# A change to a kernel

A Trainium2 kernel in raw Bass. Each change is traced through the code before it is run; then its result is given, and at the end why.

## The inputs

The reference program's inputs, by name, type and shape:

~~~text
r_price: float32 [2048]
r_x_cat: int32 [26, 2048]
L0_rec_emb_tables: float32 [26, 12500, 64]
L0_rec_Wp: float32 [1, 64]
L0_rec_bp: float32 [64]
L0_rec_W1: float32 [64, 128]
L0_rec_b1: float32 [128]
L0_rec_W2: float32 [128, 64]
L0_rec_b2: float32 [64]
L0_rec_Wt1: float32 [415, 256]
L0_rec_bt1: float32 [256]
L0_rec_Wt2: float32 [256, 1]
L0_rec_bt2: float32 [1]
~~~

## The kernel

This version passes the check below.

~~~python
from contextlib import ExitStack
import concourse.bass as bass
from concourse import mybir
FIELDS, VOCAB, BATCH, D = 26, 12500, 2048, 64
BM1, BM2, TM1 = 128, 64, 256
P = 128
TILES = BATCH // P
SLOTS = FIELDS + 1
PAD = 32
QUAD = 32
GROUP = P // QUAD
HALF = P // 2
UNITS = 2
UNIT = HALF // UNITS
GROUPS = HALF // GROUP
ROUNDS = 4
RG = GROUPS // ROUNDS
SLABS = -(-SLOTS // GROUP)
BANK = 512
CHUNKS = [(0, 8), (8, 16), (16, 24), (24, 26)]
WARM = {TILES - 2: (0, 12, 4, 1, 1), TILES - 1: (0, 7, 3, 1, 1)}
TO_GRAM, TO_TOP = 4, 5
NPAIR = SLOTS * (SLOTS - 1) // 2
WP, BP, B1, B2, BT1, WT2, BT2 = 0, 1, 2, 3, 4, 6, 8
CONSTS = 9
def rec_kernel(nc, price, x_cat, table, consts, w1, w2, wt1_pairs, wt1_dense, out):
    fp32, i32, u32 = mybir.dt.float32, mybir.dt.int32, mybir.dt.uint32
    ALU, ACT = mybir.AluOpType, mybir.ActivationFunctionType
    with ExitStack() as ctx:
        def sb(name, shape, dt=fp32):
            return ctx.enter_context(nc.sbuf_tensor(name, shape, dt))
        def pb(name, shape):
            return ctx.enter_context(nc.psum_tensor(name, shape, fp32))
        def sem(name):
            return ctx.enter_context(nc.semaphore(name))
        raw_idx = sb("raw_idx", [P, TILES * FIELDS], i32)
        field_base = sb("field_base", [P, FIELDS], i32)
        last_base = sb("last_base", [P, FIELDS], i32)
        wrap = sb("wrap", [P, TILES * FIELDS])
        wrapped = sb("wrapped", [P, TILES * FIELDS])
        clamped = sb("clamped", [P, TILES * FIELDS])
        row_idx = sb("row_idx", [P, (TILES + 1) * FIELDS])
        tile_idx = sb("tile_idx", [P, FIELDS], u32)
        gathered = sb("gathered", [P, FIELDS * D])
        feats = sb("feats", [P, HALF, PAD])
        gram = sb("gram", [P, SLABS * P])
        ident = sb("ident", [P, P])
        price_bc = sb("price_bc", [P, BATCH])
        dense = sb("dense", [D, P])
        hidden = sb("hidden", [BM1, P])
        dense_out = sb("dense_out", [BM2, P])
        top = sb("top", [P, 2 * P])
        scores = sb("scores", [1, BATCH])
        consts_sb = sb("consts_sb", [P, CONSTS])
        w1_sb, w2_sb = sb("w1_sb", [D, BM1]), sb("w2_sb", [BM1, BM2])
        wt1p_sb, wt1d_sb = sb("wt1p_sb", [P, SLABS * TM1]), sb("wt1d_sb", [BM2, TM1])
        def const(col, part=slice(0, P)):
            return consts_sb[part, col:col + 1]
        ps_gram = [pb(f"ps_gram{i}", [P, 2 * BANK]) for i in range(2)]
        ps_trans = [pb(f"ps_trans{i}", [P, BANK]) for i in range(2)]
        ps_mlp = [pb(f"ps_mlp{i}", [P, BANK]) for i in range(2)]
        ps_top = [ps_mlp[m][:, 0:P] for m in range(2)]
        ps_hidden = ps_mlp[0][:, P:2 * P]
        ps_dense_out = ps_mlp[0][0:BM2, 2 * P:3 * P]
        ps_score = ps_mlp[1][0:1, P:2 * P]
        first_idx_loaded = sem("first_idx_loaded")
        idx_loaded = sem("idx_loaded")
        base_made = sem("base_made")
        idx_step = sem("idx_step")
        rows_made = sem("rows_made")
        small_loaded = sem("small_loaded")
        price_loaded = sem("price_loaded")
        pairs_loaded = sem("pairs_loaded")
        ident_zeroed = sem("ident_zeroed")
        ident_made = sem("ident_made")
        feats_zeroed = sem("feats_zeroed")
        tile_idx_set = [sem(f"tile_idx_set{c}") for c in range(len(CHUNKS))]
        chunk_gathered = [sem(f"chunk_gathered{c}") for c in range(len(CHUNKS))]
        chunk_transposed = [sem(f"chunk_transposed{c}") for c in range(len(CHUNKS))]
        trans_evac_dve = sem("trans_evac_dve")
        trans_evac_act = sem("trans_evac_act")
        dense_made = sem("dense_made")
        dense_slot_set = sem("dense_slot_set")
        hidden_summed = sem("hidden_summed")
        hidden_made = sem("hidden_made")
        dense_out_summed = sem("dense_out_summed")
        dense_out_made = sem("dense_out_made")
        gram_done = sem("gram_done")
        gram_evac_dve = sem("gram_evac_dve")
        gram_evac_act = sem("gram_evac_act")
        top_summed = [sem(f"top_summed{m}") for m in range(2)]
        top_made = sem("top_made")
        score_summed = sem("score_summed")
        score_stored = sem("score_stored")
        out_written = sem("out_written")
        rows = table.rearrange("f v d -> (f v) d")
        NC = len(CHUNKS)
        gram_to = gram[:, :].rearrange("p (j h g s) -> p h g j s", j=SLABS, h=2, g=GROUPS, s=GROUP)
        gram_from = [ps[:, :].rearrange("p (h g s j c) -> p h g s j c", h=2, g=RG, s=GROUP, j=PAD // GROUP, c=GROUP)
                     for ps in ps_gram]
        def evacuate_gram(copy, r, quads):
            last = None
            for s in quads:
                for c in range(GROUP):
                    last = copy(gram_to[QUAD * c:QUAD * (c + 1), :, RG * r:RG * (r + 1), :, s],
                                gram_from[r % 2][QUAD * s:QUAD * (s + 1), :, :, s, 0:SLABS, c])
            return last
        def evacuate_chunk(copy, c, q):
            f0, f1 = CHUNKS[c]
            n = (f1 - f0) // 2
            src = ps_trans[c % 2][:, 0:n * P].rearrange("p (k h b) -> p h b k", k=n, h=2)
            for h in range(2):
                last = copy(feats[D * h:D * (h + 1), :, 1 + f0 + q:f1 + q:2], src[D * q:D * (q + 1), h, :, :])
            return last
        def evacuate_unit_chunk(copy, c, kk):
            f0, f1 = CHUNKS[c]
            src = ps_trans[c % 2][:, :].rearrange("p (m q h b) -> p m q h b", m=BANK // P, q=2, h=2)
            for u in range(UNITS):
                slots = [s for s in range(f0 + kk, f1, 2) if s // (FIELDS // 2) == u]
                if not slots:
                    continue
                m0, n, f = (slots[0] - f0) // 2, len(slots), 1 + 2 * (slots[0] % (FIELDS // 2))
                for h in range(2):
                    dst = feats[D * h:D * (h + 1), UNIT * u:UNIT * (u + 1), f:f + 4 * n]
                    dst = dst.rearrange("p b (m r) -> p m r b", r=4)[:, :, 0:2, :]
                    last = copy(dst, src[D * kk:D * (kk + 1), m0:m0 + n, :, h, :])
            return last
        block = ctx.enter_context(nc.Block())
        @block.sync
        def _(sp):
            sp.dma_start(raw_idx[:, 0:FIELDS], x_cat[:, 0:FIELDS]).then_inc(first_idx_loaded, 16)
            sp.dma_start(raw_idx[:, FIELDS:], x_cat[:, FIELDS:]).then_inc(idx_loaded, 16)
            sp.dma_start(price_bc[:, :], price.rearrange("(o b) -> o b", o=1).to_broadcast([P, BATCH])).then_inc(price_loaded, 16)
            sp.dma_start(wt1p_sb[:, :], wt1_pairs).then_inc(pairs_loaded, 16)
            sp.wait_ge(score_stored, TILES + 1)
            sp.dma_start(out.rearrange("(o b) -> o b", o=1), scores[:, :]).then_inc(out_written, 16)
            sp.wait_ge(out_written, 16)
        @block.gpsimd
        def _(pool):
            pool.iota(field_base[:, :], pattern=[[VOCAB, FIELDS]], base=0, channel_multiplier=0).then_inc(base_made, 1)
            for q in range(2):
                pool.wait_ge(base_made, q + 1)
                pool.iota(last_base[HALF * q:HALF * (q + 1), :], pattern=[[0, UNITS], [2 * VOCAB, FIELDS // 2]],
                          base=q * VOCAB, channel_multiplier=0).then_inc(base_made, 1)
            pool.wait_ge(base_made, 3)
            pool.memset(ident[:, :], 0.0).then_inc(ident_zeroed, 1)
            pool.wait_ge(ident_zeroed, 1)
            pool.affine_select(out=ident[:, :], in_=ident[:, :], compare_op=ALU.not_equal, fill=1.0,
                               base=0, pattern=[[-1, P]], channel_multiplier=1).then_inc(ident_made, 1)
            with pool.Fori(0, TILES) as t:
                for c, (f0, f1) in enumerate(CHUNKS):
                    pool.wait_ge(tile_idx_set[c], t + 1)
                    pool.nop(nofuse=True)
                    for f in range(f0, f1):
                        pool.indirect_dma_start(out=gathered[:, f * D:(f + 1) * D], out_offset=None, in_=rows,
                                                in_offset=bass.IndirectOffsetOnAxis(ap=tile_idx[:, f:f + 1], axis=0))\
                            .then_inc(chunk_gathered[c], 16)
        @block.scalar
        def _(act):
            act.dma_start(consts_sb[:, :], consts).then_inc(small_loaded, 16)
            act.dma_start(w1_sb[:, :], w1).then_inc(small_loaded, 16)
            act.dma_start(w2_sb[:, :], w2).then_inc(small_loaded, 16)
            act.dma_start(wt1d_sb[:, :], wt1_dense).then_inc(small_loaded, 16)
            act.wait_ge(small_loaded, 16 * 4)
            act.wait_ge(price_loaded, 16)
            act.wait_ge(feats_zeroed, 1)
            act.wait_ge(rows_made, 3)
            act.sem_inc(trans_evac_act, 2)
            act.sem_inc(gram_evac_act, 2)
            act.sem_inc(score_stored, 1)
            def dense_features(dst, part, first, n, t):
                return nc.scalar.activation(dst, price_bc[part, bass.ds(t * P + first, n)], ACT.Identity,
                                            bias=const(BP, part), scale=const(WP, part))
            def odd_fields(c, t, next_indices=True, evacuate=evacuate_chunk):
                f0, f1 = CHUNKS[c]
                act.wait_ge(chunk_transposed[c], t + 1)
                if next_indices:
                    nc.scalar.copy(tile_idx[:, f0:f1], row_idx[:, bass.ds((t + 1) * FIELDS + f0, f1 - f0)])\
                        .then_inc(tile_idx_set[c], 1)
                evacuate(nc.scalar.copy, c, 1).then_inc(trans_evac_act, 1)
            def gram_round(r, t):
                act.wait_ge(gram_done, ROUNDS * t + r + 1)
                evacuate_gram(nc.scalar.copy, r, (2, 3)).then_inc(gram_evac_act, 1)
            def dense_parts(t):
                dense_features(dense[:, :], slice(0, D), 0, P, t).then_inc(dense_made, 1)
                dense_features(feats[0:D, :, 0], slice(0, D), 0, HALF, t).then_inc(dense_slot_set, 1)
                dense_features(feats[D:P, :, 0], slice(D, P), HALF, HALF, t).then_inc(dense_slot_set, 1)
            def hidden_relu(t):
                act.wait_ge(hidden_summed, t + 1)
                nc.scalar.activation(hidden[:, :], ps_hidden, ACT.Relu, bias=const(B1)).then_inc(hidden_made, 1)
            def dense_out_relu(t):
                act.wait_ge(dense_out_summed, t + 1)
                nc.scalar.activation(dense_out[:, :], ps_dense_out, ACT.Relu, bias=const(B2, slice(0, BM2)))\
                    .then_inc(dense_out_made, 1)
            def top_relu(t):
                act.wait_ge(top_summed[0], t + 1)
                nc.scalar.activation(top[:, 0:P], ps_top[0], ACT.Relu, bias=const(BT1)).then_inc(top_made, 1)
            def store_scores(t):
                act.wait_ge(score_summed, t + 1)
                nc.scalar.activation(scores[:, bass.ds(t * P, P)], ps_score, ACT.Identity,
                                     bias=const(BT2, slice(0, 1))).then_inc(score_stored, 1)
            def tile(t, first=False, next_evacuate=evacuate_chunk):
                dense_parts(t)
                odd_fields(1, t)
                hidden_relu(t)
                odd_fields(2, t)
                dense_out_relu(t)
                odd_fields(3, t)
                if not first:
                    store_scores(t - 1)
                for r in range(ROUNDS):
                    gram_round(r, t)
                odd_fields(0, t + 1, evacuate=next_evacuate)
                top_relu(t)
            odd_fields(0, 0)
            tile(0, first=True)
            with act.Fori(1, TILES - 2) as t:
                tile(t)
            tile(TILES - 2, next_evacuate=evacuate_unit_chunk)
            t = TILES - 1
            dense_parts(t)
            odd_fields(1, t, False, evacuate_unit_chunk)
            hidden_relu(t)
            dense_out_relu(t)
            store_scores(t - 1)
            for r in range(ROUNDS // 2):
                gram_round(r, t)
            odd_fields(2, t, False, evacuate_unit_chunk)
            odd_fields(3, t, False, evacuate_unit_chunk)
            for r in range(ROUNDS // 2, ROUNDS):
                gram_round(r, t)
            top_relu(t)
            store_scores(t)
        @block.vector
        def _(dve):
            steps = [0]
            def step(instruction):
                instruction.then_inc(idx_step, 1)
                steps[0] += 1
                dve.wait_ge(idx_step, steps[0])
            def clamp(a, b):
                step(nc.vector.tensor_scalar(wrap[:, a:b], raw_idx[:, a:b], 0.0, float(VOCAB), ALU.is_lt, ALU.mult))
                step(nc.vector.tensor_tensor(wrapped[:, a:b], wrap[:, a:b], raw_idx[:, a:b], ALU.add))
                step(nc.vector.tensor_scalar(clamped[:, a:b], wrapped[:, a:b], 0.0, float(VOCAB - 1), ALU.max, ALU.min))
            dve.wait_ge(first_idx_loaded, 16)
            clamp(0, FIELDS)
            dve.wait_ge(base_made, 3)
            for c, (f0, f1) in enumerate(CHUNKS):
                nc.vector.tensor_tensor(tile_idx[:, f0:f1], clamped[:, f0:f1], field_base[:, f0:f1], ALU.add)\
                    .then_inc(tile_idx_set[c], 1)
            dve.wait_ge(idx_loaded, 16)
            clamp(FIELDS, TILES * FIELDS)
            a, b = FIELDS, (TILES - 1) * FIELDS
            nc.vector.tensor_tensor(row_idx[:, a:b].rearrange("p (t f) -> p t f", f=FIELDS),
                                    clamped[:, a:b].rearrange("p (t f) -> p t f", f=FIELDS),
                                    field_base[:, :].rearrange("p (o f) -> p o f", o=1)
                                    .to_broadcast([P, TILES - 2, FIELDS]), ALU.add).then_inc(rows_made, 1)
            nc.vector.tensor_tensor(row_idx[:, b:b + FIELDS], clamped[:, b:b + FIELDS], last_base[:, :], ALU.add)\
                .then_inc(rows_made, 1)
            nc.vector.memset(row_idx[:, TILES * FIELDS:], 0.0).then_inc(rows_made, 1)
            nc.vector.memset(feats[:, :, :], 0.0).then_inc(feats_zeroed, 1)
            dve.wait_ge(feats_zeroed, 1)
            dve.wait_ge(small_loaded, 16 * 4)
            dve.sem_inc(trans_evac_dve, 2)
            dve.sem_inc(gram_evac_dve, 2)
            def even_fields(c, t, evacuate=evacuate_chunk):
                dve.wait_ge(chunk_transposed[c], t + 1)
                evacuate(nc.vector.tensor_copy, c, 0).then_inc(trans_evac_dve, 1)
            def gram_round(r, t):
                dve.wait_ge(gram_done, ROUNDS * t + r + 1)
                evacuate_gram(nc.vector.tensor_copy, r, (0, 1)).then_inc(gram_evac_dve, 1)
            def top_relu(t):
                dve.wait_ge(top_summed[1], t + 1)
                nc.vector.tensor_scalar(top[:, P:2 * P], ps_top[1], const(BT1 + 1), 0.0, ALU.add, ALU.max)\
                    .then_inc(top_made, 1)
            def tile(t, next_evacuate=evacuate_chunk):
                for c in range(1, NC):
                    even_fields(c, t)
                for r in range(ROUNDS):
                    gram_round(r, t)
                even_fields(0, t + 1, next_evacuate)
                top_relu(t)
            even_fields(0, 0)
            with dve.Fori(0, TILES - 2) as t:
                tile(t)
            tile(TILES - 2, evacuate_unit_chunk)
            t = TILES - 1
            even_fields(1, t, evacuate_unit_chunk)
            for r in range(ROUNDS // 2):
                gram_round(r, t)
            even_fields(2, t, evacuate_unit_chunk)
            even_fields(3, t, evacuate_unit_chunk)
            for r in range(ROUNDS // 2, ROUNDS):
                gram_round(r, t)
            top_relu(t)
        @block.tensor
        def _(pe):
            pe.wait_ge(ident_made, 1)
            pe.wait_ge(small_loaded, 16 * 4)
            pe.wait_ge(pairs_loaded, 16)
            def keep_warm(t, place, bank):
                if isinstance(t, int) and t in WARM and place > 0:
                    for _ in range(WARM[t][place - 1]):
                        nc.tensor.matmul(ps_trans[bank][:, 0:TM1], ident[:, :], wt1p_sb[:, 0:TM1], start=True, stop=True)
            def transpose_chunk(t, c):
                f0, f1 = CHUNKS[c]
                pe.wait_ge(trans_evac_dve, NC * t + c + 1)
                pe.wait_ge(trans_evac_act, NC * t + c + 1)
                keep_warm(t, c, c % 2)
                pe.wait_ge(chunk_gathered[c], 16 * (f1 - f0) * (t + 1))
                for k in range((f1 - f0) // 2):
                    f = f0 + 2 * k
                    last = nc.tensor.transpose(ps_trans[c % 2][:, k * P:(k + 1) * P],
                                               gathered[:, f * D:(f + 2) * D], ident[:, :])
                last.then_inc(chunk_transposed[c], 1)
            def hidden_layer(t):
                pe.wait_ge(dense_made, t + 1)
                nc.tensor.matmul(ps_hidden, w1_sb[:, :], dense[:, :], start=True, stop=True).then_inc(hidden_summed, 1)
            def dense_out_layer(t):
                pe.wait_ge(hidden_made, t + 1)
                nc.tensor.matmul(ps_dense_out, w2_sb[:, :], hidden[:, :], start=True, stop=True)\
                    .then_inc(dense_out_summed, 1)
            def gram_rounds(t, rounds, chunks):
                if chunks == NC and isinstance(t, int):
                    pe.wait_ge(trans_evac_dve, NC * t + NC + 1)
                    pe.wait_ge(trans_evac_act, NC * t + NC + 1)
                    keep_warm(t, TO_GRAM, 0)
                pe.wait_ge(trans_evac_dve, NC * t + chunks + 2)
                pe.wait_ge(trans_evac_act, NC * t + chunks + 2)
                pe.wait_ge(dense_slot_set, 2 * t + 2)
                for r in rounds:
                    pe.wait_ge(gram_evac_dve, ROUNDS * t + r + 1)
                    pe.wait_ge(gram_evac_act, ROUNDS * t + r + 1)
                    for g in range(RG):
                        for h in range(2):
                            at = (RG * r + g) * GROUP
                            group = feats[D * h:D * (h + 1), at:at + GROUP, :].rearrange("p s j -> p (s j)")
                            last = nc.tensor.matmul(ps_gram[r % 2][:, h * BANK + g * P:h * BANK + (g + 1) * P],
                                                    group, group, start=True, stop=True)
                    last.then_inc(gram_done, 1)
            def top_layer(t):
                for m in range(2):
                    if m == 0:
                        pe.wait_ge(dense_out_made, t + 1)
                    else:
                        pe.wait_ge(score_stored, t + 1)
                    nc.tensor.matmul(ps_top[m], wt1d_sb[:, m * P:(m + 1) * P], dense_out[:, :], start=True, stop=False)
                    if m == 0:
                        keep_warm(t, TO_TOP, 1)
                        pe.wait_ge(gram_evac_dve, ROUNDS * t + ROUNDS + 2)
                        pe.wait_ge(gram_evac_act, ROUNDS * t + ROUNDS + 2)
                    for j in range(SLABS):
                        last = nc.tensor.matmul(ps_top[m], wt1p_sb[:, j * TM1 + m * P:j * TM1 + (m + 1) * P],
                                                gram[:, j * P:(j + 1) * P], start=False, stop=(j == SLABS - 1))
                    last.then_inc(top_summed[m], 1)
            def score(t):
                pe.wait_ge(top_made, 2 * t + 2)
                for m in range(2):
                    last = nc.tensor.matmul(ps_score, const(WT2 + m), top[:, m * P:(m + 1) * P],
                                            start=(m == 0), stop=(m == 1))
                last.then_inc(score_summed, 1)
            def tile(t, first=False):
                transpose_chunk(t, 1)
                if not first:
                    score(t - 1)
                hidden_layer(t)
                transpose_chunk(t, 2)
                dense_out_layer(t)
                transpose_chunk(t, 3)
                gram_rounds(t, range(ROUNDS), NC)
                transpose_chunk(t + 1, 0)
                top_layer(t)
            transpose_chunk(0, 0)
            tile(0, first=True)
            with pe.Fori(1, TILES - 2) as t:
                tile(t)
            tile(TILES - 2)
            t = TILES - 1
            transpose_chunk(t, 1)
            score(t - 1)
            hidden_layer(t)
            dense_out_layer(t)
            gram_rounds(t, range(ROUNDS // 2), 2)
            transpose_chunk(t, 2)
            transpose_chunk(t, 3)
            gram_rounds(t, range(ROUNDS // 2, ROUNDS), NC)
            top_layer(t)
            score(t)
def pair_places():
    slot = [f + 1 for f in range(FIELDS)] + [0]
    places = []
    for a in range(SLOTS):
        for b in range(a + 1, SLOTS):
            i, j = sorted((slot[a], slot[b]))
            places.append((QUAD * (j % GROUP) + i, j // GROUP))
    return places
def kernel(**inputs):
    import numpy as _np
    import concourse.bacc as _bacc
    from concourse import mybir as _mybir
    from concourse.bass_utils import run_bass_kernel_spmd as _run
    x = {k: _np.asarray(v) for k, v in inputs.items()}
    wt1 = x["L0_rec_Wt1"]
    at = _np.array(pair_places())
    pairs = _np.zeros((P, SLABS, TM1), wt1.dtype)
    pairs[at[:, 0], at[:, 1]] = wt1[:NPAIR]
    consts = _np.zeros((P, CONSTS), wt1.dtype)
    for half in (0, D):
        consts[half:half + D, WP] = x["L0_rec_Wp"][0]
        consts[half:half + D, BP] = x["L0_rec_bp"]
    consts[:BM1, B1] = x["L0_rec_b1"]
    consts[:BM2, B2] = x["L0_rec_b2"]
    consts[:, BT1:BT1 + 2] = x["L0_rec_bt1"].reshape(2, P).T
    consts[:, WT2:WT2 + 2] = x["L0_rec_Wt2"].reshape(2, P).T
    consts[0, BT2] = x["L0_rec_bt2"][0]
    cat = x["r_x_cat"].reshape(FIELDS, TILES, P)
    idx = cat.transpose(2, 1, 0).copy()
    idx[:, -1] = cat[:, -1].reshape(FIELDS // 2, 2, 2, UNITS, UNIT).transpose(1, 2, 4, 3, 0).reshape(P, FIELDS)
    idx = idx.reshape(P, TILES * FIELDS)
    laid = {
        "price": x["r_price"],
        "x_cat": idx,
        "table": x["L0_rec_emb_tables"],
        "consts": consts,
        "w1": x["L0_rec_W1"], "w2": x["L0_rec_W2"],
        "wt1_pairs": pairs.reshape(P, SLABS * TM1), "wt1_dense": wt1[NPAIR:],
    }
    nc = _bacc.Bacc("TRN2", target_bir_lowering=False, num_devices=1)
    arrays, args = {}, []
    for name, a in laid.items():
        a = _np.ascontiguousarray(a)
        arrays[f"in_{name}"] = a
        args.append(nc.dram_tensor(f"in_{name}", a.shape, _mybir.dt.from_np(a.dtype), kind="ExternalInput").ap())
    out = nc.dram_tensor("out_0", (BATCH,), _mybir.dt.float32, kind="ExternalOutput").ap()
    rec_kernel(nc, *args, out)
    r = _run(nc, [arrays], core_ids=[0])
    return r.results[0]["out_0"]
~~~

## The check

Each version is built for the chip and then run in the instruction-level simulator with its race detector on. The run must end, and the outputs must be finite and agree with the reference within bounds. A version can fail by a data race, a semaphore race, a deadlock, NaN or inf, wrong values, a read of memory that it has not written, or a refusal by the build. The simulator fills memory that was never written with NaN and refuses most reads of bytes that still belong to an earlier tile.

## Change 1, to the kernel above

~~~diff
--- before.py
+++ after.py
@@ -10,20 +10,23 @@
 QUAD = 32
 GROUP = P // QUAD
 HALF = P // 2
-UNITS = 2
+UNITS = 4
 UNIT = HALF // UNITS
+BLOCKS = P // (2 * UNIT)
 GROUPS = HALF // GROUP
-ROUNDS = 4
+ROUNDS = UNITS
 RG = GROUPS // ROUNDS
 SLABS = -(-SLOTS // GROUP)
 BANK = 512
 CHUNKS = [(0, 8), (8, 16), (16, 24), (24, 26)]
+COMPLETE = [[u for u in range(UNITS) if (f0 if c > 1 else 0) < -(-(u + 1) * FIELDS // BLOCKS) <= f1 and c > 0]
+            for c, (f0, f1) in enumerate(CHUNKS)]
 WARM = {TILES - 2: (0, 12, 4, 1, 1), TILES - 1: (0, 7, 3, 1, 1)}
 TO_GRAM, TO_TOP = 4, 5
 NPAIR = SLOTS * (SLOTS - 1) // 2
 WP, BP, B1, B2, BT1, WT2, BT2 = 0, 1, 2, 3, 4, 6, 8
 CONSTS = 9
-def rec_kernel(nc, price, x_cat, table, consts, w1, w2, wt1_pairs, wt1_dense, out):
+def rec_kernel(nc, price, x_cat, last_rows, table, consts, w1, w2, wt1_pairs, wt1_dense, out):
     fp32, i32, u32 = mybir.dt.float32, mybir.dt.int32, mybir.dt.uint32
     ALU, ACT = mybir.AluOpType, mybir.ActivationFunctionType
     with ExitStack() as ctx:
@@ -114,22 +117,33 @@
             return last
         def evacuate_unit_chunk(copy, c, kk):
             f0, f1 = CHUNKS[c]
-            src = ps_trans[c % 2][:, :].rearrange("p (m q h b) -> p m q h b", m=BANK // P, q=2, h=2)
+            src = ps_trans[c % 2][:, :].rearrange("p (m q h b) -> p m q h b", m=BANK // P, q=BLOCKS, h=2)
             for u in range(UNITS):
-                slots = [s for s in range(f0 + kk, f1, 2) if s // (FIELDS // 2) == u]
-                if not slots:
-                    continue
-                m0, n, f = (slots[0] - f0) // 2, len(slots), 1 + 2 * (slots[0] % (FIELDS // 2))
-                for h in range(2):
-                    dst = feats[D * h:D * (h + 1), UNIT * u:UNIT * (u + 1), f:f + 4 * n]
-                    dst = dst.rearrange("p b (m r) -> p m r b", r=4)[:, :, 0:2, :]
-                    last = copy(dst, src[D * kk:D * (kk + 1), m0:m0 + n, :, h, :])
+                runs = []
+                for s in range(f0 + kk, f1, 2):
+                    quads = [q for q in range(BLOCKS) if (BLOCKS * s + q) // FIELDS == u]
+                    if quads and runs and runs[-1][1] == quads:
+                        runs[-1][0].append(s)
+                    elif quads:
+                        runs.append(([s], quads))
+                for slots, quads in runs:
+                    m0, n, q0, q1 = (slots[0] - f0) // 2, len(slots), quads[0], quads[-1] + 1
+                    at = 1 + BLOCKS * slots[0] + q0 - FIELDS * u
+                    for h in range(2):
+                        dst = feats[D * h:D * (h + 1), UNIT * u:UNIT * (u + 1), :]
+                        if n > 1:
+                            dst = dst[:, :, at:at + 2 * BLOCKS * n].rearrange("p b (m r) -> p m r b", r=2 * BLOCKS)
+                            dst = dst[:, :, 0:q1 - q0, :]
+                        else:
+                            dst = dst[:, :, at:at + q1 - q0].rearrange("p b (m r) -> p m r b", m=1)
+                        last = copy(dst, src[D * kk:D * (kk + 1), m0:m0 + n, q0:q1, h, :])
             return last
         block = ctx.enter_context(nc.Block())
         @block.sync
         def _(sp):
             sp.dma_start(raw_idx[:, 0:FIELDS], x_cat[:, 0:FIELDS]).then_inc(first_idx_loaded, 16)
             sp.dma_start(raw_idx[:, FIELDS:], x_cat[:, FIELDS:]).then_inc(idx_loaded, 16)
+            sp.dma_start(last_base[:, :], last_rows).then_inc(idx_loaded, 16)
             sp.dma_start(price_bc[:, :], price.rearrange("(o b) -> o b", o=1).to_broadcast([P, BATCH])).then_inc(price_loaded, 16)
             sp.dma_start(wt1p_sb[:, :], wt1_pairs).then_inc(pairs_loaded, 16)
             sp.wait_ge(score_stored, TILES + 1)
@@ -138,11 +152,7 @@
         @block.gpsimd
         def _(pool):
             pool.iota(field_base[:, :], pattern=[[VOCAB, FIELDS]], base=0, channel_multiplier=0).then_inc(base_made, 1)
-            for q in range(2):
-                pool.wait_ge(base_made, q + 1)
-                pool.iota(last_base[HALF * q:HALF * (q + 1), :], pattern=[[0, UNITS], [2 * VOCAB, FIELDS // 2]],
-                          base=q * VOCAB, channel_multiplier=0).then_inc(base_made, 1)
-            pool.wait_ge(base_made, 3)
+            pool.wait_ge(base_made, 1)
             pool.memset(ident[:, :], 0.0).then_inc(ident_zeroed, 1)
             pool.wait_ge(ident_zeroed, 1)
             pool.affine_select(out=ident[:, :], in_=ident[:, :], compare_op=ALU.not_equal, fill=1.0,
@@ -219,16 +229,14 @@
             tile(TILES - 2, next_evacuate=evacuate_unit_chunk)
             t = TILES - 1
             dense_parts(t)
-            odd_fields(1, t, False, evacuate_unit_chunk)
-            hidden_relu(t)
-            dense_out_relu(t)
-            store_scores(t - 1)
-            for r in range(ROUNDS // 2):
-                gram_round(r, t)
-            odd_fields(2, t, False, evacuate_unit_chunk)
-            odd_fields(3, t, False, evacuate_unit_chunk)
-            for r in range(ROUNDS // 2, ROUNDS):
-                gram_round(r, t)
+            for c in range(1, NC):
+                odd_fields(c, t, False, evacuate_unit_chunk)
+                if c == 1:
+                    hidden_relu(t)
+                    dense_out_relu(t)
+                    store_scores(t - 1)
+                for r in COMPLETE[c]:
+                    gram_round(r, t)
             top_relu(t)
             store_scores(t)
         @block.vector
@@ -244,11 +252,11 @@
                 step(nc.vector.tensor_scalar(clamped[:, a:b], wrapped[:, a:b], 0.0, float(VOCAB - 1), ALU.max, ALU.min))
             dve.wait_ge(first_idx_loaded, 16)
             clamp(0, FIELDS)
-            dve.wait_ge(base_made, 3)
+            dve.wait_ge(base_made, 1)
             for c, (f0, f1) in enumerate(CHUNKS):
                 nc.vector.tensor_tensor(tile_idx[:, f0:f1], clamped[:, f0:f1], field_base[:, f0:f1], ALU.add)\
                     .then_inc(tile_idx_set[c], 1)
-            dve.wait_ge(idx_loaded, 16)
+            dve.wait_ge(idx_loaded, 32)
             clamp(FIELDS, TILES * FIELDS)
             a, b = FIELDS, (TILES - 1) * FIELDS
             nc.vector.tensor_tensor(row_idx[:, a:b].rearrange("p (t f) -> p t f", f=FIELDS),
@@ -285,13 +293,10 @@
                 tile(t)
             tile(TILES - 2, evacuate_unit_chunk)
             t = TILES - 1
-            even_fields(1, t, evacuate_unit_chunk)
-            for r in range(ROUNDS // 2):
-                gram_round(r, t)
-            even_fields(2, t, evacuate_unit_chunk)
-            even_fields(3, t, evacuate_unit_chunk)
-            for r in range(ROUNDS // 2, ROUNDS):
-                gram_round(r, t)
+            for c in range(1, NC):
+                even_fields(c, t, evacuate_unit_chunk)
+                for r in COMPLETE[c]:
+                    gram_round(r, t)
             top_relu(t)
         @block.tensor
         def _(pe):
@@ -376,14 +381,13 @@
                 tile(t)
             tile(TILES - 2)
             t = TILES - 1
-            transpose_chunk(t, 1)
-            score(t - 1)
-            hidden_layer(t)
-            dense_out_layer(t)
-            gram_rounds(t, range(ROUNDS // 2), 2)
-            transpose_chunk(t, 2)
-            transpose_chunk(t, 3)
-            gram_rounds(t, range(ROUNDS // 2, ROUNDS), NC)
+            for c in range(1, NC):
+                transpose_chunk(t, c)
+                if c == 1:
+                    score(t - 1)
+                    hidden_layer(t)
+                    dense_out_layer(t)
+                gram_rounds(t, COMPLETE[c], c + 1)
             top_layer(t)
             score(t)
 def pair_places():
@@ -415,11 +419,15 @@
     consts[0, BT2] = x["L0_rec_bt2"][0]
     cat = x["r_x_cat"].reshape(FIELDS, TILES, P)
     idx = cat.transpose(2, 1, 0).copy()
-    idx[:, -1] = cat[:, -1].reshape(FIELDS // 2, 2, 2, UNITS, UNIT).transpose(1, 2, 4, 3, 0).reshape(P, FIELDS)
+    last = cat[:, -1].reshape(FIELDS, 2, UNITS, UNIT).transpose(2, 0, 1, 3).reshape(FIELDS, BLOCKS, 2 * UNIT)
+    idx[:, -1] = last.transpose(1, 2, 0).reshape(P, FIELDS)
+    block = BLOCKS * _np.arange(FIELDS)[None, :] + _np.arange(P)[:, None] // (2 * UNIT)
+    last_rows = (block % FIELDS * VOCAB).astype(_np.int32)
     idx = idx.reshape(P, TILES * FIELDS)
     laid = {
         "price": x["r_price"],
         "x_cat": idx,
+        "last_rows": last_rows,
         "table": x["L0_rec_emb_tables"],
         "consts": consts,
         "w1": x["L0_rec_W1"], "w2": x["L0_rec_W2"],
~~~

### Trace

1. The diff, hunk by hunk.
 - Constants: `UNITS` 2→4 (`UNIT` 32→16), new `BLOCKS`, `ROUNDS = UNITS`, new `COMPLETE`; `rec_kernel` gains `last_rows`.
 - `evacuate_unit_chunk`: new runs over slots and quads, reading `ps_trans`, writing `feats`.
 - sync: a new DMA into `last_base`, +16 on `idx_loaded`.
 - gpsimd: the `last_base` iotas and the `base_made` counts 2 and 3 go.
 - scalar, vector, tensor: the last tile becomes a loop over `c` with `COMPLETE[c]`.
 - vector: waits become `base_made` 1 and `idx_loaded` 32.
 - host: new last-tile layout and the `last_rows` array.

2. Constants. `UNIT = 64 // 4 = 16`, `BLOCKS = 128 // 32 = 4`, `GROUPS = 16`, `ROUNDS = 4` and `RG = 4` as before. The expression `-(-(u + 1) * FIELDS // BLOCKS)` gives 7, 13, 20, 26 for u = 0..3. For c=1 the lower bound is 0 and `f1` is 16, so u = 0, 1. For c=2, 16 < 20 <= 24 gives u = 2. For c=3, 24 < 26 <= 26 gives u = 3. `COMPLETE` is [[], [0,1], [2], [3]]; every round appears once and in order.

3. Does round r read exactly unit r? `at = (RG * r + g) * GROUP` spans samples 16r to 16r+15, and unit u is `UNIT * u:UNIT * (u + 1)`. They coincide.

4. Host layout. `cat[:, -1]` is viewed as (field, h, u, b), sample 64h+16u+b. After `transpose(2, 0, 1, 3)` the flat block number is 26u+field, reshaped to (slot s, quad q) with 4s+q = 26u+field, and 32 columns 16h+b. Row p = 32q+16h+b of `idx[:, -1]` at column s therefore holds that block. `last_rows` takes block 4s + p//32, modulo 26, times 12500, which is the same field. Both sides are [128, 26], int32. The parameter order price, x_cat, last_rows, table matches the order of `laid`.

5. Unit evacuation, source side. The view splits 512 columns as m=4, q=4, h=2, b=16, so inside a pair column = 32q+16h+b, matching step 4. Partition half `D * kk` is slot `f0 + 2m + kk`; `m0 = (slots[0] - f0) // 2` gives 0 for slots 0 and 1, as needed.

6. Destination side: can `at + 2 * BLOCKS * n` pass `PAD` = 32 and break the rearrange? Every run is listed.
 - Chunk 0 even: unit 0 slots 0,2,4 → 1:25; slot 6 quads 0,1 → 25:27; unit 1 slot 6 quads 2,3 → 1:3.
 - Chunk 0 odd: slots 1,3,5 → 5:29; unit 1 slot 7 → 3:7.
 - Chunk 1 even: unit 1 slots 8,10,12 → 7:31; unit 2 slot 14 → 5:9.
 - Chunk 1 odd: unit 1 slots 9,11 → 11:27; unit 2 slots 13,15 → 1:17.
 - Chunk 2 even: unit 2 slots 16,18 → 13:29; unit 3 slots 20,22 → 3:19.
 - Chunk 2 odd: unit 2 slot 17 → 17:21, slot 19 quads 0,1 → 25:27; unit 3 slot 19 quads 2,3 → 1:3, slots 21,23 → 7:23.
 - Chunk 3: slot 24 → 19:23, slot 25 → 23:27.
 The largest end is 31. With `[:, :, 0:q1 - q0, :]` keeping four of each eight, every unit gets positions 1..26 once, position 1+field. No two engines write one element.

7. Shapes. For n>1 both sides are [64, n, 4, 16]; for n=1, [64, 1, 2 or 4, 16]. That is a partition dimension and three free dimensions, and the tensors' partition dimension stays dim 0, the form the Trainium skill's SBUF page asks for. Each copy reads PSUM and writes SBUF in fp32 on the vector or scalar engine, which both may do. `last` is set for each call, since every chunk has at least one run for each parity.

8. `last_base` now comes from HBM. Who orders it before the add? Two DMAs raise `idx_loaded` by 16 each and the only wait is `dve.wait_ge(idx_loaded, 32)`, the total of both. The skill's DMA page warns that a shared semaphore may pass an intermediate count early; the full sum cannot. The add into `row_idx[:, b:b + FIELDS]` follows that wait.

9. `base_made`. The first iota raises it to 1 on completion and is its only increment now; pool and vector both wait for 1. No wait for 2 or 3 remains. `field_base` is covered.

10. Last tile on the tensor engine, t = 15. Order: transpose 1, score, hidden, dense out, rounds 0 and 1, transpose 2, round 2, transpose 3, round 3, top. `gram_rounds(t, COMPLETE[c], c + 1)` waits for `NC * t + chunks + 2`: 64, 65, 66. The evacuation semaphores start at 2 and reach 63 after chunk 0 of tile 15, so 64, 65, 66 mean chunks 1, 2, 3 evacuated. Unit 0 and 1 need blocks up to 51 (slot 12), unit 2 up to 77 (slot 19), unit 3 up to 103: all present when read.

11. Deadlock? Vector runs even 1, gram 0, 1, even 2, gram 2, even 3, gram 3; scalar runs the same with hidden, dense-out and scores after odd 1. Transpose 2 waits for 63 and transpose 3 for 64, both met earlier. Round 2 waits for gram evacuation 63 = 2+60+1, i.e. round 0 evacuated; round 3 for 64, round 1. Each engine's waits point to earlier work on the others, so no cycle arises.

12. Could an evacuation overwrite `feats` that a round is reading? Chunk 2 writes units 2 and 3, after both engines waited for `gram_done` of rounds 0 and 1. Chunk 3 writes unit 3, after `gram_done` of round 2. Chunk 0 of tile 15 is evacuated after all four rounds of tile 14, and chunk 1 follows it in program order on the same engine. No overlap.

13. PSUM. `keep_warm` at c=2 targets bank 0 after count 63, at c=3 bank 1 after 64, and at `TO_GRAM` bank 0 after 65, so chunks 0, 1 and 2 are out. At `TO_TOP`, bank 1 follows the wait for 66. The two evacuating engines read partitions 0–63 and 64–127 of a bank, different quadrants, which the skill's PSUM page allows. `ps_gram[r % 2]` is reused only after both evacuations.

14. Weighing. The riskiest new access is the strided `feats` write with its eight-wide window; `at:at + 2 * BLOCKS * n` never exceeds 31 and fills 1..26 per unit. The riskiest new ordering is round 2 before chunk 3, closed by the wait for 65 and `COMPLETE[2] = [2]`. No fault was found; the forecast is that the version passes.

Verdict before the run: it passes the check (chance of passing: 93 in 100).

### Result

The version passed the check.

## Why change 1 passed

A near version deadlocked:

~~~text
DeadlockException: Deadlock detected!
simulate(): machine quiescent with 29 timeline(s) still parked — deadlock:
  core 0 I-1096: parked on SemWait { wait: SyncWait { sync_type: semaphore, id: 123, ant_name: Some("trans_evac_dve"), wait_mode: sem_ge_imm, wait_value: Some(65), wait_reg: None }, receive_overhead_ns: 12 }
  core 0 I-1167: parked on SemWait { wait: SyncWait { sync_type: semaphore, id: 96, ant_name: Some("barrier_Pool_Activation_PE_DVE_SP_gather"), wait_mode: sem_ge_imm, wait_value: Some(4), wait_reg: None }, receive_overhead_ns: 8 }
[cut]
~~~

From that version to this one:

~~~diff
--- before.py
+++ after.py
@@ -20,5 +20,6 @@
 BANK = 512
 CHUNKS = [(0, 8), (8, 16), (16, 24), (24, 26)]
-COMPLETE = [[u for u in range(UNITS) if f0 < -(-(u + 1) * FIELDS // BLOCKS) <= f1] for f0, f1 in CHUNKS]
+COMPLETE = [[u for u in range(UNITS) if (f0 if c > 1 else 0) < -(-(u + 1) * FIELDS // BLOCKS) <= f1 and c > 0]
+            for c, (f0, f1) in enumerate(CHUNKS)]
 WARM = {TILES - 2: (0, 12, 4, 1, 1), TILES - 1: (0, 7, 3, 1, 1)}
 TO_GRAM, TO_TOP = 4, 5
~~~

The riskiest place is the list of rounds for the last tile. All three engines loop over `for c in range(1, NC)`, so a round listed under chunk 0 is never run. Unit ends `-(-(u + 1) * FIELDS // BLOCKS)` are 7, 13, 20, 26. In this version `(f0 if c > 1 else 0)` and `and c > 0` move unit 0 to chunk 1, giving [[], [0, 1], [2], [3]].

The near version gave [[0], [1], [2], [3]], so round 0 was skipped. The tensor engine's round 1 raised `gram_done` from 60 to 61, while vector and scalar waited in `gram_round(1, 15)` for `ROUNDS * t + r + 1` (see `act.wait_ge` and `dve.wait_ge` in the two `gram_round` functions) wanting 62. They never reached chunk 2's evacuation, so `trans_evac_dve` stayed at 2 + 62 = 64. The tensor engine's next `gram_rounds` needs 60 + 3 + 2 = 65, which is the printed park on `trans_evac_dve` at 65. The printed lines name that wait; the rest of the message is cut, so the vector and scalar waits are taken from the code, whose counts give them.

The deciding rule comes from the code: counted waits need every round executed, in order. The simulator pass settles nothing about the chip.

The trace in hindsight. Step 2 decided it, by computing `COMPLETE` as [[], [0,1], [2], [3]] with every round once and in order; steps 10 and 11 carried this into the counts 64, 65, 66 and the gram waits 63 and 64, which recount correctly. The result settles, for the simulator, the strided `feats` windows of step 6 (largest end 31) and the summed `idx_loaded` wait of step 8. No step rested on left-out lines. The trace did not spell out that a round listed under chunk 0 would be skipped by `range(1, NC)`, the danger the near version shows.

To carry over. When a schedule table assigns counted rounds to loop trips, check that every round lands on a trip the loop actually makes, because a skipped round leaves every later `wait_ge` on the semaphore it raises short by one.
